# A change to a kernel

A Trainium2 kernel in Tile. Each change is traced through the code before it is run; then its result is given, and at the end why.

## The inputs

From the reference program:

~~~python
kernel_name = 'mk_recurrent_d1_jaxref_r4_487fc5'
def setup_inputs(seed: int=0):
    np.random.seed(seed)
    _w = jnp.asarray
    def _L0_attn_setup():
        import jax, jax.numpy as jnp
        import numpy as np
        HIDDEN = 512
        KEY = 512
        EPS = 1e-05
        key = jax.random.key(seed)
        k1, k2, k3 = jax.random.split(key, 3)
        B, S = (4, 512)
        x = jax.random.normal(k1, (B, S, HIDDEN), dtype=jnp.float32)
        bq = 1.0 / np.sqrt(HIDDEN)
        qkv = jax.random.uniform(k2, (HIDDEN, KEY * 3), minval=-bq, maxval=bq, dtype=jnp.float32)
        bo = 1.0 / np.sqrt(KEY)
        o_proj = jax.random.uniform(k3, (KEY, HIDDEN), minval=-bo, maxval=bo, dtype=jnp.float32)
        gamma = jnp.ones((HIDDEN,), dtype=jnp.float32)
        beta = jnp.zeros((HIDDEN,), dtype=jnp.float32)
        return {'x': x, 'qkv': qkv, 'o_proj': o_proj, 'gamma': gamma, 'beta': beta}
    _L0_attn_in = _L0_attn_setup()
    def _L0_ffn_setup():
        import jax, jax.numpy as jnp
        import numpy as np
        E, TOP_K, D, H = (8, 2, 512, 352)
        B, S = (2, 512)
        key = jax.random.key(seed)
        ks = jax.random.split(key, 8)
        x = jax.random.normal(ks[0], (B, S, D), dtype=jnp.float32)
        gate_w = jax.random.normal(ks[1], (E, D), dtype=jnp.float32) * (1.0 / np.sqrt(D))
        gate_b = jax.random.normal(ks[2], (E,), dtype=jnp.float32) * 0.01
        bias = jnp.zeros((E,), dtype=jnp.float32)
        w1 = jax.random.normal(ks[3], (E, H, D), dtype=jnp.float32) * (1.0 / np.sqrt(D))
        b1 = jax.random.normal(ks[4], (E, H), dtype=jnp.float32) * 0.01
        w2 = jax.random.normal(ks[5], (E, D, H), dtype=jnp.float32) * (1.0 / np.sqrt(H))
        b2 = jax.random.normal(ks[6], (E, D), dtype=jnp.float32) * 0.01
        return {'x': x, 'gate_w': gate_w, 'gate_b': gate_b, 'bias': bias, 'w1': w1, 'b1': b1, 'w2': w2, 'b2': b2}
    _L0_ffn_in = _L0_ffn_setup()
    _d = {'L0_attn_x': _L0_attn_in['x'], 'L0_attn_qkv': _L0_attn_in['qkv'], 'L0_attn_o_proj': _L0_attn_in['o_proj'], 'L0_attn_gamma': _L0_attn_in['gamma'], 'L0_attn_beta': _L0_attn_in['beta'], 'L0_ffn_gate_w': _L0_ffn_in['gate_w'], 'L0_ffn_gate_b': _L0_ffn_in['gate_b'], 'L0_ffn_bias': _L0_ffn_in['bias'], 'L0_ffn_w1': _L0_ffn_in['w1'], 'L0_ffn_b1': _L0_ffn_in['b1'], 'L0_ffn_w2': _L0_ffn_in['w2'], 'L0_ffn_b2': _L0_ffn_in['b2']}
    _x0 = _d['L0_attn_x']
    _d['L0_attn_x'] = jax.random.normal(jax.random.fold_in(jax.random.key(seed), 1), (2, 2048, 512), dtype=_x0.dtype)
    del _x0
    return _d
~~~

## The kernel

This version passes the check below. Parts that the changes do not touch are left out, as marked.

~~~python
import math
from contextlib import ExitStack
import concourse.bass as bass
import concourse.tile as tile
from concourse import mybir
from concourse.bass import ts
from concourse.masks import make_identity
from concourse._compat import with_exitstack
F32 = mybir.dt.float32
BF16 = mybir.dt.bfloat16
I32 = mybir.dt.int32
U16 = mybir.dt.uint16
# ... lines 13 to 16 left out
DRAM = bass.MemoryType.DRAM
P = 128
# ... lines 19 to 21 left out
def gated_attention_moe(
    ctx: ExitStack,
    tc: tile.TileContext,
    x: bass.AP,
    qkv_t: bass.AP,
    o_proj: bass.AP,
    gamma: bass.AP,
    beta: bass.AP,
    gate_wt: bass.AP,
    gate_b: bass.AP,
    gate_bias: bass.AP,
    w1_t: bass.AP,
    b1_t: bass.AP,
    w2_t: bass.AP,
    b2: bass.AP,
    out: bass.AP,
):
    nc = tc.nc
    B, S, D = x.shape
    E, _, H = w1_t.shape
    KEY = o_proj.shape[0]
    NT = B * S // P
    BT = 4
    TB = BT * P
    NB = NT // BT
    NBB = S // TB
    ND = D // P
    NK = KEY // P
    HCH = [(h, min(P, H - h)) for h in range(0, H, P)]
    NH = len(HCH)
    HL = HCH[-1][1]
    HALF = P // 2
    PAIRS = (2 * NT * P - E * 3 * HALF) // (2 * P)
    FULL = (2 * NT * P - E * HALF) // P
    NS = -(-((2 * NT * P + E * (HALF - 1)) // HALF) // 2)
    NSP = NS + NS % 2
    NM = NS - 2
    NJ = FULL + 2 * (NS - FULL)
    assert HL < P and HL % 32 == 0 and D == 512 and TB == 512
    AHEAD_OF_PAIRS = 7
    order = list(range(2 * PAIRS, 2 * PAIRS + AHEAD_OF_PAIRS)) + list(range(2 * PAIRS))
    order += list(range(len(order), NS))
    paired = range(AHEAD_OF_PAIRS, AHEAD_OF_PAIRS + 2 * PAIRS)
    assert paired.stop <= FULL
    xb = x.rearrange("b (n p) d -> p (b n) d", p=P)
    ob = out.rearrange("b (n p) d -> p (b n) d", p=P)
    dram = ctx.enter_context(tc.tile_pool(name="dram", bufs=1, space=DRAM))
    Q = P // 4
# ... lines 70 to 76 stand in the diff
    v_d = [dram.tile([P, BT, D], F32, name=f"v_d{b}") for b in range(NB)]
    zu_rows = zu_d.rearrange("(n p) d -> p n d", p=P)
    def to_planes(queue, dst, src):
        queue.dma_start(
            out=dst.rearrange("n j p e -> p (n j) e"),
            in_=src.rearrange("p n (j e) -> p (n j) e", j=4),
        )
    def from_planes(queue, dst, src):
        queue.dma_start(out=dst, in_=src.rearrange("n j (b i) e -> (j b) n (i e)", i=4))
    def turn_blocks(dst, src, rows="b i"):
        nc.vector.transpose(
            dst.rearrange(f"p c ({rows}) -> p i c b", i=4),
            src.rearrange("p (i c a) -> p i c a", i=4, a=Q),
        )
    y_rows = y_d.rearrange("(n p) d -> p n d", p=P)
    const = ctx.enter_context(tc.tile_pool(name="const", bufs=1))
    ident = const.tile([P, P], F32, name="ident")
    make_identity(nc, ident)
    gam = const.tile([P, ND], F32, name="gam")
    bet = const.tile([P, ND], F32, name="bet")
    posi = [const.tile([P, NT], I32, name=f"posi{k}") for k in range(2)]
    share = [const.tile([P, 1, NT], F32, name=f"share{k}") for k in range(2)]
    toki = const.tile([P, NSP], I32, name="toki")
    eidi = const.tile([P, NJ], I32, name="eidi")
    used = const.tile([P, 1], I32, name="used")
    b1sel = const.tile([P, NH, NJ], F32, name="b1sel")
    xscale = const.tile([P, NT], F32, name="xscale")
    xshift = const.tile([P, NT], F32, name="xshift")
    def rstd_of(pool, v, n, tag):
        def small(t):
            return pool.tile([P, BT, n], F32, name=f"{t}_{tag}", tag=f"{t}_{tag}")
        sd = small("sd")
        nc.scalar.activation(sd, v, AF.Sqrt)
        r = small("r")
        nc.vector.reciprocal(r, sd)
        c = small("c")
        nc.vector.tensor_tensor(c, r, r, ALU.mult)
        nc.vector.tensor_tensor(c, c, v, ALU.mult)
        nc.vector.tensor_scalar(c, c, -0.5, 1.5, ALU.mult, ALU.add)
        rr = small("rr")
        nc.vector.tensor_tensor(rr, r, c, ALU.mult)
        return rr
    wp = ctx.enter_context(ExitStack())
    stage_a = ExitStack()
    right = lambda st, **k: st.enter_context(tc.tile_pool(side="right", **k))
    psum = lambda st, **k: st.enter_context(tc.tile_pool(space=PSUM, **k))
    kp = right(stage_a, name="kp", bufs=BT)
    mp = right(stage_a, name="mp", bufs=1)
    stg = right(stage_a, name="stg", bufs=4)
    ps_p = psum(stage_a, name="ps_p", bufs=1)
    banks = [ps_p.tile([P, TB], F32, name=f"bank_{k}", tag=f"bank_{k}") for k in "abcd"]
    wqk = mp.tile([P, ND, D], F32, name="wqk")
    wvo = mp.tile([P, ND, D], F32, name="wvo")
    norm_a = ExitStack()
    xp = right(norm_a, name="xp", bufs=2)
    zp = right(norm_a, name="zp", bufs=BT)
    ztp = right(norm_a, name="ztp", bufs=1)
    zup = right(norm_a, name="zup", bufs=1)
    sm = right(norm_a, name="sm", bufs=2)
    ps_t = psum(norm_a, name="ps_t", bufs=2)
    ps_g = psum(norm_a, name="ps_g", bufs=1)
    z_all = zp.tile([P, BT, D], F32, name="z_all", bufs=1)
    z_own = zp.tile([P, BT, D], F32, name="z_own", bufs=1)
    xin = {}
    def load(b):
        xt = xp.tile([P, BT, D], F32, name=f"x_{b}", tag="x")
        for t in range(BT):
            queue = nc.scalar if b == 0 and t % 2 else nc.sync
            queue.dma_start(out=xt[:, t, :], in_=xb[:, b * BT + t, :])
        xin[b] = xt
    GW = P // ND
    gw = mp.tile([P, ND, GW], F32, name="gw")
    nc.vector.memset(gw, 0.0)
    b1s = const.tile([P, NH, E], F32, name="b1s")
    nc.vector.memset(b1s, 0.0)
    gb = mp.tile([P, E, 1], F32, name="gb")
    gbias = mp.tile([P, E, 1], F32, name="gbias")
    def fill_rows():
        for k in range(NM, NS):
            nc.sync.dma_start(out=y_rows[:, k, :], in_=xin[0][:, k - NM, :])
    def load_small():
# ... lines 158 to 169 stand in the diff
    w2p = wp.enter_context(tc.tile_pool(name="w2p", bufs=1, reuse_waits="tile"))
    raw = w1p.tile([P, E * ND * H], F32, name="raw", tag="w1")
    arena = w2p.tile([P, E * NH * D], F32, name="arena", tag="w2")
    w1 = []
    def load_w1(e):
        if e == 0:
            w1.append(w1p.tile([P, E, ND, H], F32, name="w1", tag="w1"))
        nc.sync.dma_start(
            out=w1[0][:, e, :, :], in_=w1_t[e].rearrange("(c p) h -> p c h", p=P)
        )
    srcs = [qkv_t[i * KEY : (i + 1) * KEY, :] for i in range(3)] + [o_proj]
    parts = [raw[:, ts(i, NK * D)].rearrange("p (c d) -> p c d", c=NK) for i in range(4)]
    def load_raw(c, pair):
        for i, queue in zip(pair, (nc.sync, nc.scalar)):
            cuts = (0, P, D) if c == 0 and i == 0 else (0, D)
            for at in (slice(*cut) for cut in zip(cuts, cuts[1:])):
                queue.dma_start(out=parts[i][:, c, at], in_=srcs[i][ts(c, P), at])
    def fold(dst, lhs, rhs, scale):
        pws = banks
        for c in range(NK):
            for r in range(ND):
                nc.tensor.matmul(
                    pws[r], lhsT=lhs[:, c, ts(r, P)], rhs=rhs[:, c, :],
                    start=(c == 0), stop=(c == NK - 1),
                )
        for r in range(ND):
            nc.scalar.mul(dst[:, r, :], pws[r], scale)
    def quarters(w):
        return [w[:, 2 * j : 2 * j + 2, ts(i, D // 2)] for i in range(2) for j in range(2)]
    def lhs_sums(s, w, parts=range(4)):
        a11, a12, a21, a22 = quarters(w)
        of = (a21, a22, ALU.add), (s[:, 0], a11, ALU.subtract), (a11, a21, ALU.subtract), (a12, s[:, 1], ALU.subtract)
        for k in parts:
            nc.vector.tensor_tensor(s[:, k], *of[k])
    def rhs_sums(t, w, parts=range(4)):
        b11, b21, b12, b22 = quarters(w)
        of = (b12, b11), (b22, t[:, 0]), (b22, b12), (b21, t[:, 1])
        for k in parts:
            nc.vector.tensor_tensor(t[:, k], *of[k], ALU.subtract)
    def fold_by_seven(dst, lhs, rhs, s, t, meanwhile):
        a11, a12, a21, a22 = quarters(lhs)
        b11, b21, b12, b22 = quarters(rhs)
        bank_a, bank_b, bank_c, bank_d = banks
        outs = dst.rearrange("p (g r) d -> p g r d", g=2)
        def whole(bank):
            return bank.rearrange("p (r d) -> p r d", r=2)
        def multiply(bank, x, y, start=False):
            for r in range(2):
                for c in range(2):
                    nc.tensor.matmul(
                        whole(bank)[:, r, :], lhsT=x[:, c, ts(r, P)], rhs=y[:, c, :],
                        start=(start and r + c == 0), stop=(c == 1), skip_group_check=True,
                    )
        def keep(i, j, bank, fifth=None):
            out = outs[:, i, :, ts(j, D // 2)]
# ... lines 225 to 231 left out
        fifth = stg.tile([P, TB], F32, name="p5_fold", tag="stg")
# ... lines 233 to 256 left out
    def norm_stats(b):
        xt = xin[b]
        mv = sm.tile([P, BT, 2], F32, name=f"mv_{b}", tag="mv")
        for t in range(BT):
            st = sm.tile([P, 6], F32, name=f"st_{b}_{t}", tag="st")
            nc.vector.bn_stats(st, xt[:, t, :])
            nc.vector.bn_aggr(mv[:, t, :], st)
# ... lines 264 to 271 left out
    def norm_rows(b):
# ... lines 273 to 285 left out
        nc.vector.tensor_copy(xscale[:, ts(b, BT)], rs[:, :, 0])
        nc.vector.scalar_tensor_tensor(
            xshift[:, ts(b, BT)], mv[:, :, 0], -1.0, rs[:, :, 0], ALU.mult, ALU.mult
        )
        ratios[b] = ratio
        if b >= BY_TE:
            to_planes(nc.sync, z_d[ts(b, BT)], z_all)
# ... lines 293 to 298 left out
    def turn_rows(b):
        if b >= BY_TE:
            zuts[b] = zup.tile([P, BT, D], F32, name=f"zuT_{b}", tag="zuT")
            from_planes(nc.sync, zuts[b], z_d[ts(b, BT)])
    def own_rows(b):
        for t in range(BT):
            dst, src = z_own[:, t, :], z_all[:, t, :]
            if b < BY_TE:
                dst = dst.rearrange("p (j c a) -> p c j a", j=4, c=ND)
                src = src.rearrange("p (c j a) -> p c j a", j=4, c=ND)
                own = ratios[b][:, t, :].unsqueeze(2).unsqueeze(3).to_broadcast([P, ND, 4, Q])
# ... lines 310 to 312 left out
    def store_rows(b):
        nc.sync.dma_start(out=zu_rows[:, ts(b, BT), :], in_=z_own)
    def keys(b):
        zT = ztp.tile([P, ND, TB], F32, name=f"zT_{b}", tag="zT")
        kT = kp.tile([P, ND, TB], F32, name=f"kT_{b}", tag="kT")
        if b < BY_TE:
            for c in range(ND):
                pt = ps_t.tile([P, TB], F32, name=f"pz_{b}_{c}", tag="pt")
                for t in range(BT):
                    nc.tensor.transpose(pt[:, ts(t, P)], z_all[:, t, ts(c, P)], ident)
                nc.scalar.copy(zT[:, c, :], pt)
        else:
            zuT = zuts.pop(b)
            for t in range(BT):
                turn_blocks(zT[:, :, ts(t, P)], zuT[:, t, :])
        def scaled(c):
            nc.scalar.activation(
                kT[:, c, :], zT[:, c, :], AF.Identity,
                scale=gam[:, c : c + 1], bias=bet[:, c : c + 1],
# ... lines 332 to 350 left out
    def score(b):
        zT = zts.pop(b)
        pg = ps_g.tile([P, TB], F32, name=f"pg_{b}", tag="pg")
# ... lines 354 to 359 left out
    def sum_scores(b):
        part = zp.tile([P, TB], F32, name=f"part_{b}", tag="part", bufs=1)
        nc.scalar.copy(part, pgs.pop(b))
        pgs[b] = part
    def keep_scores(b):
        part, ratio = pgs.pop(b), ratios.pop(b)
        pgt = ps_g.tile([P, BT, ND, GW], F32, name=f"pgt_{b}", tag="pgt")
        for t in range(BT):
            nc.tensor.transpose(
                pgt[:, t, :, :].rearrange("p c e -> p (c e)"), part[:, ts(t, P)], ident
# ... lines 370 to 374 left out
        nc.vector.tensor_tensor(
            sc[:, :, ts(b, BT)], sums,
            ratio.rearrange("p t o -> p o t").to_broadcast([P, E, BT]), ALU.mult,
        )
    def unit(b, u):
# ... lines 380 to 382 left out
        for c in range(ND):
            if u < ND:
                nc.tensor.matmul(
                    po, lhsT=wqk[:, c, ts(r, P)], rhs=kT[:, c, :],
                    start=(c == 0), stop=(c == ND - 1),
                )
            else:
                nc.tensor.matmul(
                    po, lhsT=kT[:, c, ts(r, P)], rhs=wvo[:, c, :],
                    start=(c == 0), stop=(c == ND - 1),
                )
        o = stg.tile([P, TB], F32, name=f"j_{b}_{u}", tag="stg")
# ... lines 395 to 399 left out
    NRAW = E * H // D
    HD = D // 2
    wsums, ksums = {}, {}
    areas = [arena[:, ts(i, ND * D)] for i in range(E * NH // ND)]
# ... lines 404 to 408 left out
    def key_sums(b):
        assert all(k != b for _, _, _, k in pending)
        s = ksums[b] = four(2 + b % 3)
        b11, b12, b21, b22 = (
            kts[b][:, 2 * i : 2 * i + 2, ts(j, HD)] for i in range(2) for j in range(2)
# ... lines 414 to 421 left out
        yield from ((0, k) for k in (1, 5, 2, 6))
# ... lines 423 to 427 left out
    def one_product(i, k):
        b, of_q = items[i]
        w, s, t = wqk if of_q else wvo, wsums["q" if of_q else "v"], ksums.get(b)
        a11, a12, a21, a22 = (w[:, 2 * j : 2 * j + 2, ts(i, HD)] for i in range(2) for j in range(2))
        b11, b12, b21, b22 = (
            kts[b][:, 2 * i : 2 * i + 2, ts(j, HD)] for i in range(2) for j in range(2)
        )
        if k == 2 and i in (first_late, first_late + 2):
            late_outs.append(kp.tile([P, ND * D], F32, name=f"so_{i}", tag="kT"))
        outs = (
            raw[:, ts(i % NRAW, ND * D)] if i < first_late
# ... lines 439 to 442 left out
        def multiply(bank, x, y, start=False):
            ps = bank.rearrange("p (r d) -> p r d", r=2)
            lhs, rhs = (x, y) if of_q else (y, x)
            for r in range(2):
                for c in range(2):
                    nc.tensor.matmul(
                        ps[:, r, :], lhsT=lhs[:, c, ts(r, P)], rhs=rhs[:, c, :],
                        start=(start and r + c == 0), stop=(c == 1), skip_group_check=True,
                    )
        def place(i, j):
            g, c = (i, j) if of_q else (j, i)
            return outs[:, g, :, ts(c, HD)]
        def whole(bank):
            return bank.rearrange("p (r d) -> p r d", r=2)
        def with_fifth(out, bank):
            nc.scalar.copy(out, whole(bank))
            deferred.append((made[0], nc.vector.tensor_tensor, (out, out, whole(FIFTH[i]), ALU.add)))
# ... lines 460 to 463 left out
        elif k == 5:
            multiply(bank_d, s[:, 0], t[:, 0], start=True)
            FIFTH[i] = stg.tile([P, TB], F32, name=f"p5_{i}", tag="stg")
# ... lines 467 to 491 left out
    GROUP = 8
    def route():
        with ExitStack() as rt:
            rp = rt.enter_context(tc.tile_pool(name="rp", bufs=1))
            hot = rt.enter_context(tc.tile_pool(name="hot", bufs=2))
# ... lines 497 to 522 left out
            nc.gpsimd.iota(half_i[:, :FULL], pattern=[[2, FULL]], base=0, channel_multiplier=0)
            nc.gpsimd.iota(
                half_i[:, FULL:], pattern=[[1, NJ - FULL]], base=2 * FULL, channel_multiplier=0
# ... lines 526 to 528 left out
            lane = counting("lane", [[1, Q], [Q, 4]], dt=BF16)
# ... lines 530 to 624 left out
            for k, past in enumerate(later):
# ... lines 626 to 632 left out
            def invert():
                at, which, k, t0 = groups.pop()
                for i in range(GROUP):
                    nc.tensor.matmul(
                        inv_p, lhsT=at[:, i, :], rhs=which[:, i, :, :],
                        start=(k == 0 and t0 + i == 0), stop=(k == 1 and t0 + i == NT - 1),
                    )
            for k, oh in enumerate((oh1, oh2)):
# ... lines 641 to 651 left out
                for t0 in range(0, NT, GROUP):
                    def along(v, n):
                        return v[:, t0 : t0 + GROUP].unsqueeze(2).to_broadcast([P, GROUP, n])
                    at = hot.tile([P, GROUP, P], BF16, name=f"at_{k}_{t0}", tag="at")
                    nc.vector.tensor_tensor(
                        at, lane.unsqueeze(1).to_broadcast([P, GROUP, P]),
# ... lines 658 to 669 left out
                    groups.append((at, which, k, t0))
# ... lines 671 to 688 left out
            for k in range(3):
# ... lines 690 to 695 left out
                begun.append(n)
# ... lines 697 to 708 left out
            for c in range(NH):
                nc.vector.tensor_tensor(
                    ge, mine_e, b1s[:, c, :].unsqueeze(1).to_broadcast(GS), ALU.mult
                )
                sum_e(b1sel[:, c, :])
# ... lines 714 to 722 left out
    def put(i, f, *args):
        between.setdefault(i, []).append((f, args))
# ... lines 725 to 728 left out
    for b in range(1, NB):
        at = begin[b]
        put(at, keys, b)
        put(at + 3, both, b)
        put(at + (4 if b == NB - 1 else 7), keep_scores, b)
# ... lines 734 to 745 left out
    in_order = ctx.enter_context(tc.manual_schedule())
    warm = ps_t.tile([P, TB], F32, name="warm", tag="pt")
# ... lines 748 to 773 left out
        key_sums(0)
    def rows_and_sums():
        norm_roots(1)
        norm_rows(1)
        weight_sums(wqk, "q")
    fold_by_seven(
        wvo, parts[2], parts[3], *fold_sums,
        [lambda: scale_some(2), lambda: scale_some(1), scale_last, rows_and_sums,
         lambda: score(0), lambda: sum_scores(0)],
    )
    weight_sums(wvo, "v")
    def pieces():
        n = 0
        for i, k in chain_of_products():
            if k is None:
                unit(*units.pop(next(j for j, (b, _) in enumerate(units) if b == SEVEN)))
                yield
                continue
            made[0] = n
            add_due()
            one_product(i, k)
            scale_next()
            n += 1
            if n * 4 // 7 > (n - 1) * 4 // 7:
                units.pop(0)
                yield
        while units:
            add_due(0)
            unit(*units.pop(0))
            while unstored:
                store(*unstored.pop(0))
            yield
    def sum_keys(i):
        b = i // (2 * ND) + 1
        if i == LAST:
            key_sums(SEVEN - 1)
        elif i % (2 * ND) == 4 and b < SEVEN - 1:
            if b == 1:
                scale_all()
            key_sums(b)
    projected = pieces()
    for i in range(LAST + 1):
        next(projected)
        for f, args in between.pop(i, []):
            f(*args)
        sum_keys(i)
    scale_all()
# ... lines 821 to 832 stand in the diff
    xhp = st.enter_context(tc.tile_pool(name="xhp", bufs=1))
    xs = xsp.tile([P, 4, D], F32, name="xs")
    xring = xhp.tile([P, 4, D], F32, name="xring")
    FIRST, SENT = 8, 6
    def gather(i):
        nc.gpsimd.indirect_dma_start(
            out=xs[:, (i + 1) % 4, :], out_offset=None, in_=zu_d,
            in_offset=bass.IndirectOffsetOnAxis(ap=toki[:, order[i] : order[i] + 1], axis=0),
        )
    w2_left = [4, 5, 6, 7, 0, 1, 2, 3]
    done = LAST
    W2_FROM = 2 * ND * (SEVEN - 1) + 4
    for n in route():
        for _ in range(n):
            next(projected)
            done += 1
            for f, args in between.pop(done, []):
                f(*args)
            sum_keys(done)
            if done >= W2_FROM:
                load_w2(w2_left.pop(0))
    att = ctx.enter_context(ExitStack())
    aks, aqs, avs = {}, {}, {}
    def fetch(store, pool, src, name, tag):
        def part(b, c):
            if c == 0:
                store[b] = pool().tile([P, src[b].shape[1], src[b].shape[2]], F32, name=f"{name}_{b}", tag=tag)
            nc.sync.dma_start(out=store[b][:, c, :], in_=src[b][:, c, :])
        return part
    def fetch_q(n, c):
        b, t = divmod(seq[2 * n] // 2, BT // 2)
        if c == 0:
            aqs[seq[2 * n] // 2] = qp2.tile([P, ND, 2 * P], F32, name=f"q2_{n}", tag="qT")
        half = slice(c * ND // 2, (c + 1) * ND // 2)
        nc.sync.dma_start(
            out=aqs[seq[2 * n] // 2][:, half, :], in_=qt_d[b][:, half, ts(t, 2 * P)]
        )
    assert B == 2 and NBB == 4
    seq = [t for t in reversed(range(NBB * BT))]
    seq += [NBB * BT + t for t in (8, 9, 0, 1, 6, 7, 2, 3, 4, 5, 10, 11, 12, 13, 14, 15)]
    assert all(seq[s] // 2 == seq[s + 1] // 2 for s in range(0, NT, 2))
    fetch_k = fetch(aks, lambda: kp2, kt_d, "k2", "kT")
    fetch_v = fetch(avs, lambda: vp, v_d, "v2", "v")
    NQ = 2
    early = [(fetch_q, 0, c) for c in range(2)]
# ... lines 878 to 889 stand in the diff
        assert k + n <= 4
        return slice(k, k + n)
    def turn(i, n=1):
# ... lines 893 to 899 stand in the diff
    def join(i):
        xT = xtp.tile([P, ND, P], F32, name=f"xT_{i}", tag="xT")
        turn_blocks(xT, xring[:, (i + 1) % 4, :], "i b")
        xts[i] = xT
    def places(i):
        if i < FULL:
            return [(slice(0, P), order[i])]
        return [(slice(k * HALF, (k + 1) * HALF), 2 * i - FULL + k) for k in range(2)]
    def expert(j, engine):
        return nc.values_load(
            eidi[0:1, j : j + 1], engines=[engine], min_val=0, max_val=E - 1,
            skip_runtime_bounds_check_because="a sum of E comparisons, the first of them true, less one",
        )
    def copy_w1(i):
        if i >= FULL:
            ev = expert(places(i)[1][1], mybir.EngineType.Activation)
            nc.scalar.copy(w1c, w1[0][:, bass.ds(ev, 1), :, :].rearrange("p o c h -> p (o c) h"))
    def copy_w2(i):
        if i >= FULL:
            ev = expert(places(i)[1][1], mybir.EngineType.DVE)
            for rows, c in ((P, slice(0, NH - 1)), (HL + 1, slice(NH - 1, NH))):
                nc.vector.tensor_copy(
                    w2c[:rows, c, :],
                    w2[:rows, bass.ds(ev, 1), c, :].rearrange("p o c d -> p (o c) d"),
                )
    def up(i):
        ev = experts[i] = expert(places(i)[0][1], mybir.EngineType.PE)
        xT = xts.pop(i)
        ph = ps_a.tile([P, TB], F32, name=f"ph_{i}", tag="a")[:, :H]
        for c in range(ND):
            rhs = [w1[0][:, bass.ds(ev, 1), c, :].rearrange("p o h -> p (o h)")]
            rhs += [w1c[:, c, :] for _ in places(i)[1:]]
            for k, (at, _) in enumerate(places(i)):
                nc.tensor.matmul(
                    ph[at, :], lhsT=xT[:, c, at], rhs=rhs[k],
                    start=(c == 0), stop=(c == ND - 1),
                )
        phs[i] = ph
    H2 = H // 2
    w1s, xsums = [], {}
    def w1_sums(e, i):
        if not w1s:
            w1s.append(wsp.tile([P, E, 4, ND // 2, H2], F32, name="w1s"))
        b11, b12, b21, b22 = (
            w1[0][:, e : e + 2, 2 * i : 2 * i + 2, ts(j, H2)] for i in range(2) for j in range(2)
        )
        t = [w1s[0][:, e : e + 2, k] for k in range(4)]
        x1, x2 = ((b12, b11), (b22, t[0]), (b22, b12), (b21, t[1]))[i]
        engine = nc.gpsimd if (e, i) == (0, 2) else nc.vector
        engine.tensor_tensor(t[i], x1, x2, ALU.subtract)
    def x_sums(i):
        q = wsp.tile([P, 3, ND // 2, P], F32, name=f"xs4_{i}", tag="xs4")
        (a11, a12), (a21, a22) = ([xts[i + k][:, 2 * j : 2 * j + 2] for j in range(2)] for k in range(2))
        s1, s2, s4 = (q[:, k] for k in range(3))
        for dst, x1, x2, op_ in (
            (s1, a21, a22, ALU.add), (a21, a11, a21, ALU.subtract),
            (s2, s1, a11, ALU.subtract), (s4, a12, s2, ALU.subtract),
        ):
            nc.vector.tensor_tensor(dst, x1, x2, op_)
        xsums[i] = s1, s2, a21, s4
    def up_pair(i):
        ev = experts[i] = experts[i + 1] = expert(order[i], mybir.EngineType.PE)
        (a11, a12), (_, a22) = ([xts[i + k][:, 2 * j : 2 * j + 2] for j in range(2)] for k in range(2))
        s1, s2, s3, s4 = xsums.pop(i)
        hs = [hu[:, (i + k + 1) % NHU, :H] for k in range(2)]
        (c11, c12), (c21, c22) = ([h[:, ts(j, H2)] for j in range(2)] for h in hs)
        def b(r, j):
            return lambda c: w1[0][:, bass.ds(ev, 1), 2 * r + c, ts(j, H2)]
        def t(k):
            return lambda c: w1s[0][:, bass.ds(ev, 1), k - 1, c, :]
        def made(x, y):
            ps = ps_a.tile([P, TB], F32, name="p7", tag="a")[:, :H2]
            for c in range(ND // 2):
                nc.tensor.matmul(
                    ps, lhsT=x[:, c], rhs=y(c).rearrange("p o h -> p (o h)"),
                    start=(c == 0), stop=(c == ND // 2 - 1),
                )
            return ps
        def add(out, x, y):
            nc.vector.tensor_tensor(out, x, y, ALU.add)
        nc.scalar.copy(c11, made(a11, b(0, 0)))
        p2 = made(a12, b(1, 0))
        add(c12, made(s2, t(2)), c11)
        add(c11, p2, c11)
        add(c21, made(s3, t(3)), c12)
        p5 = made(s1, t(1))
        add(c22, p5, c21)
        add(c12, p5, c12)
        add(c12, made(s4, b(1, 1)), c12)
        add(c21, made(a22, t(4)), c21)
        for k in range(2):
            del xts[i + k]
# ... lines 992 to 1006 stand in the diff
        ht = hts.pop(i)
        ev = experts.pop(i)
        py = ps_b.tile([P, D], F32, name=f"py_{i}", tag="b")
        for c, (_, hn) in enumerate(HCH):
            k = hn + 1 if c == NH - 1 else hn
            rhs = [w2[:k, bass.ds(ev, 1), c, :].rearrange("p o d -> p (o d)")]
            rhs += [w2c[:k, c, :] for _ in places(i)[1:]]
            for n, (at, _) in enumerate(places(i)):
                nc.tensor.matmul(
                    py[at, :], lhsT=ht[:k, c, at], rhs=rhs[n],
                    start=(c == 0), stop=(c == NH - 1),
                )
        pys[i] = py
    def keep_y(i, copy=nc.vector.tensor_copy):
        y = yp.tile([P, D], F32, name=f"y_{i}", tag="y")
        copy(y, pys.pop(i))
        nc.sync.dma_start(out=y_rows[:, order[i], :], in_=y)
    pys = {}
    sums_left = [(e, k) for e in range(0, E, 2) for k in range(4)]
    def experts_step(i):
# ... lines 1027 to 1038 stand in the diff
            at(gather, FIRST)
        if i + 1 not in xts:
# ... lines 1041 to 1073 stand in the diff
        if i + 2 in paired:
            x_sums(i + 2)
    widths, scored, halves, turned, sums, gates, outs = {}, {}, {}, {}, {}, {}, {}
    OUT = 4
    SCORED = (0, 1, 2, 3, 13, 14, 15)
    FAST = SCORED + (4,)
    def place(s):
        b, t = divmod(seq[s], BT)
        return b, t, b - b % NBB
    def begin_scores(s):
        b, t, first = place(s)
        widths[s] = [TB] * (b - first) + [(t + 1) * P]
        mx = sm.tile([P, NBB], F32, name=f"mx_{s}", tag="mx")
        nm = sm.tile([P, 1], F32, name=f"nm_{s}", tag="nm")
        scored[s] = mx, nm, []
    def room(s):
        longest = max(
            (place(k)[0] - place(k)[2]) * TB + (place(k)[1] + 1) * P for k in range(s % 4, NT, 4)
        )
        turned[s] = tp.tile([P, longest], F32, name=f"pT_{s}", tag=f"pT{s % 4}", bufs=1)
    def maximum(s, src, at):
        mx, _, pieces = scored[s]
        nc.vector.tensor_reduce(mx[:, len(pieces) : len(pieces) + 1], src, AX.X, ALU.max)
        pieces.append((src, at))
    def direct(s):
        return range(2 if s // 2 in SCORED else 0, len(widths[s]))
    def chunk_scores(s, j):
        b, t, first = place(s)
        w = widths[s][j]
        ps = ps_a.tile([P, TB], F32, name=f"ps_{s}_{j}", tag="a")
        for c in range(ND):
            nc.tensor.matmul(
                ps[:, :w], lhsT=aqs[seq[s] // 2][:, c, ts(t % 2, P)], rhs=aks[first + j][:, c, :w],
                start=(c == 0), stop=(c == ND - 1),
            )
        if first + j == b:
            nc.vector.tensor_tensor(ps[:, w - P : w], ps[:, w - P : w], keep, ALU.min)
        maximum(s, ps[:, :w], j * TB)
    kds = slice(0, ND // 2), slice(ND // 2, ND)
    qsums, bsums = {}, {}
    def query_sums(s, engine):
        q = qsums[s] = sq.tile([P, 4, ND // 2, P], F32, name=f"sq_{s}", tag="sq")
        (a11, a12), (a21, a22) = (
            [aqs[seq[s] // 2][:, d, ts(seq[s + i] % 2, P)] for d in kds] for i in range(2)
        )
        engine.tensor_tensor(q[:, 0], a21, a22, ALU.add)
        engine.tensor_tensor(q[:, 1], q[:, 0], a11, ALU.subtract)
        engine.tensor_tensor(q[:, 2], a11, a21, ALU.subtract)
        engine.tensor_tensor(q[:, 3], a12, q[:, 1], ALU.subtract)
    def block_sums(first, parts=(1, 2, 3, 4)):
        if 1 in parts:
            bsums[first] = kt.tile([P, 4, ND // 2, TB], F32, name=f"tk_{first}", tag="tk")
# ... lines 1126 to 1131 left out
    def fast_scores(s, pools, meanwhile=()):
        first = place(s)[2]
        (a11, a12), (a21, a22) = (
            [aqs[seq[s] // 2][:, d, ts(seq[s + i] % 2, P)] for d in kds] for i in range(2)
        )
        (b11, b12), (b21, b22) = ([aks[first + j][:, d, :] for j in range(2)] for d in kds)
        q, k = qsums.pop(s), bsums[first]
        (c11, c12), (c21, c22) = (
            [turned[s + i][:, ts(j, TB)].rearrange("p (j c a) -> p j c a", j=4, c=BT) for j in range(2)]
            for i in range(2)
        )
        meanwhile = list(meanwhile)
        count = [0]
        def made(x, y):
            pool, tag = pools[count[0] % len(pools)]
            count[0] += 1
            ps = pool.tile([P, TB], F32, name=f"p7_{s}_{count[0]}", tag=tag)
            for c in range(ND // 2):
                nc.tensor.matmul(
                    ps, lhsT=x[:, c], rhs=y[:, c], start=(c == 0), stop=(c == ND // 2 - 1)
                )
            return ps.rearrange("p (c j a) -> p j c a", j=4, c=BT)
        def add(out, x, y):
            nc.vector.tensor_tensor(out, x, y, ALU.add)
        def others(n):
            while meanwhile and n:
                f, *args = meanwhile.pop(0)
                f(*args)
                n -= 1
        p1 = made(a11, b11)
        if s == 2:
            nc.vector.tensor_copy(c11, p1)
        else:
            nc.scalar.copy(c11, p1)
        p2 = made(a12, b21)
        add(c12, made(q[:, 1], k[:, 1]), c11)
        add(c11, p2, c11)
        add(c21, made(q[:, 2], k[:, 2]), c12)
        p5 = made(q[:, 0], k[:, 0])
        add(c22, p5, c21)
        add(c12, p5, c12)
        others(1)
        add(c12, made(q[:, 3], b22), c12)
        maximum(s, turned[s][:, : 2 * TB], 0)
        others(1)
        add(c21, made(a22, k[:, 3]), c21)
        others(len(meanwhile))
    def end_scores(s):
        mx, nm, pieces = scored[s]
        nc.vector.tensor_reduce(nm, mx[:, : len(pieces)], AX.X, ALU.max, negate=True)
# ... lines 1182 to 1189 stand in the diff
                load_w2(w2_left.pop(0))
    while w2_left:
        load_w2(w2_left.pop(0))
    stage_a.close()
    yp = st.enter_context(tc.tile_pool(name="yp", bufs=2))
    sm = right(att, name="sm2", bufs=4)
    pairs_st = ExitStack()
    wsp = right(pairs_st, name="wsp", bufs=1)
    ps_b = psum(att, name="ps_b", bufs=3, reuse_waits="tile")
    ps_a = psum(att, name="ps_a", bufs=5, reuse_waits="tile")
    keep = sm.tile([P, P], F32, name="keep", tag="keep", bufs=1)
    nc.gpsimd.memset(keep, HUGE)
    nc.gpsimd.affine_select(
        out=keep, in_=keep, compare_op=ALU.is_ge, fill=-HUGE,
        base=0, pattern=[[-1, P]], channel_multiplier=1,
    )
    for i in range(NM):
        if i in paired:
            if (i - paired.start) % 2 == 0:
                pair_step(i)
            continue
        if i == paired.stop:
            pairs_st.close()
            right_st = lambda **k: right(reuse_waits="tile", **k)
            kp2 = right_st(st=att, name="kp2", bufs=NBB)
            qp2 = right_st(st=att, name="qp2", bufs=NQ)
            sq = right_st(st=att, name="sq", bufs=1)
            wcp = right_st(st=st, name="wcp", bufs=1)
            w1c = wcp.tile([P, ND, H], F32, name="w1c")
            w2c = wcp.tile([P, NH, D], F32, name="w2c")
        experts_step(i)
        if i < paired.start:
            if i + 1 == paired.start:
                join(i + 2)
                x_sums(i + 1)
        for _ in range(3):
            if i >= paired.stop and early:
                f, b, c = early.pop(0)
                f(b, c)
                if not early:
                    query_sums(0, nc.gpsimd)
    copy_w2(NM - DOWN)
    for s in range(2):
        begin_scores(s)
    for j in direct(0):
        chunk_scores(0, j)
    for i in range(NM, NM + DOWN + 2):
        experts_step(i)
    n_used = nc.values_load(used[0:1, 0:1], min_val=0, max_val=2 * NS)
    with tc.If(n_used > 2 * NM):
        for i in range(NM, NS):
            gather(i)
            turn(i)
            read_back(written)
            join(i)
# ... lines 1245 to 1251 stand in the diff
            keep_y(i)
    st.close()
    wp.close()
    left = lambda **k: att.enter_context(tc.tile_pool(reuse_waits="tile", **k))
    kt = left(name="kt", bufs=1)
    php = left(name="php", bufs=1)
    tp = left(name="tp", bufs=1)
    vp = left(name="vp2", bufs=NBB)
    cp = left(name="cp", bufs=1)
    op = left(name="op", bufs=2)
    def exponentials(s):
        _, nm, pieces = scored.pop(s)
        rs = sm.tile([P, NBB], F32, name=f"rs_{s}", tag="rs")
        sums[s], halves[s] = rs[:, : len(pieces)], []
        for j, (src, at) in enumerate(pieces):
            src_w = src.shape[1]
            end = at + src_w
            dst = turned[s][:, at:end]
            if src_w <= TB and not by_te(s):
                dst = dst.rearrange("p (j c a) -> p c j a", j=4, a=Q)
                src = src.rearrange("p (c j a) -> p c j a", j=4, a=Q)
            nc.scalar.activation(dst, src, AF.Exp, bias=nm, accum_out=rs[:, j : j + 1])
            if by_te(s):
                continue
            n = -(-src_w // TB)
            p_d = dram.tile([n, 4, P, src_w // n // 4], F32, name=f"p_d_{s}_{at}")
            to_planes(nc.scalar, p_d, turned[s][:, at:end].rearrange("p (n e) -> p n e", n=n))
            puT = php.tile([P, n, TB], F32, name=f"puT_{s}_{at}", tag=f"puT{n}", bufs=(2, 4)[n == 1])
            puT = puT[:, :, : src_w // n]
            from_planes(nc.sync, puT, p_d)
            halves[s] += [(puT[:, k, :], at + k * TB, src_w // n) for k in range(n)]
    def by_te(s):
        return sum(widths[s]) <= 3 * P
    def turn_p(s):
        n = sum(widths[s])
        pt = ps_a.tile([P, TB], F32, name=f"pt_{s}", tag="a")
        for k in range(n // P):
            nc.tensor.transpose(pt[:, ts(k, P)], turned[s][:, ts(k, P)], ident)
        nc.scalar.copy(turned[s][:, :n], pt[:, :n])
    def join_p(s):
        puT, k, w = halves[s].pop(0)
        turn_blocks(turned[s][:, k : k + w].rearrange("p (c q) -> p c q", q=P), puT)
    def values(s):
        po = ps_b.tile([P, D], F32, name=f"po_{s}", tag="b")
        product(po, s, 0, place_keys(s), slice(0, D))
        outs[s] = po
    def place_keys(s):
        return place(s)[1] + 1 + (place(s)[0] - place(s)[2]) * BT
    def product(dst, s, k0, k1, cols, start=True):
        first = place(s)[2]
        for k in range(k0, k1):
            nc.tensor.matmul(
                dst, lhsT=turned[s][:, ts(k, P)], rhs=avs[first + k // BT][:, k % BT, cols],
# ... lines 1305 to 1347 left out
    def bank(s, name):
        return ps_b.tile([P, D], F32, name=f"{name}_{s}", tag="b")
# ... lines 1350 to 1413 left out
    def gather_y(s):
        rows[s] = [op.tile([P, 2, D], F32, name=f"yg0_{s}", tag="yg0")]
        for i in range(2):
            rows[s].append(op.tile([P, D], F32, name=f"yg1_{s + i}", tag="yg1"))
            n = seq[s + i]
            for k, y in enumerate((rows[s][0][:, i, :], rows[s][-1])):
# ... lines 1420 to 1423 left out
    def gate(s):
        g, *ys = rows.pop(s)
        for i, y in enumerate(ys):
# ... lines 1427 to 1429 left out
            gates[s + i].append(g[:, i, :])
        nc.scalar.activation(g, g, AF.Silu)
    def attended(s):
        n = seq[s]
        o = outs[s] if s // 2 in FAST else op.tile([P, D], F32, name=f"o_{s}", tag="o", bufs=4)
        nc.scalar.activation(
            o, outs[s], AF.Identity, scale=sums[s], bias=xshift[:, n : n + 1]
# ... lines 1437 to 1476 left out
    ):
        for i, step in enumerate(steps):
            later.setdefault(step, []).append((f, b, (i + 1,)))
# ... lines 1480 to 1484 left out
    for s in range(NT + OUT + 2):
# ... lines 1486 to 1500 left out
        for k in range(NT):
            if k not in AHEAD:
                wait = 4 - k % 2 if k // 2 in FAST else 3
                if s == k + wait:
                    late.append((attended, k))
# ... lines 1506 to 1532 left out
        if s < NT and s % 2 == 0 and len(pair) == 2:
            pools = [(ps_a, "a")] * 5 + [(ps_b, "b"), (ps_a, "a")]
            if s < 3:
                pools = [(ps_b, "b")] * 3 + [(ps_a, "a")]
# ... lines 1537 to 1561 left out
        if s < NT:
            if s != 1:
                exponentials(s)
            if s % 2 == 0 and len(pair) == 2:
                maximum(s + 1, turned[s + 1][:, : 2 * TB], 0)
# ... lines 1567 to 1615 left out
def _layouts(i):
# ... lines 1617 to 1619 left out
    laid = {
# ... lines 1621 to 1629 left out
        "b1_t": a["L0_ffn_b1"].T,
        "w2_t": a["L0_ffn_w2"].transpose(0, 2, 1),
# ... lines 1632 to 1634 left out
def kernel(**inputs):
# ... lines 1636 to 1639 left out
    for name, a in _layouts(inputs).items():
        arrays[f"in_{name}_dram"] = a
        args.append(
            nc.dram_tensor(
# ... lines 1644 to 1647 left out
    args.append(nc.dram_tensor("out_0_dram", shape, F32, kind="ExternalOutput").ap())
# ... lines 1649 to 1652 left out
~~~

## The check

Each version is built for the chip and then run in the instruction-level simulator with its race detector on. The run must end, and the outputs must be finite and agree with the reference within bounds. A version can fail by a data race, a semaphore race, a deadlock, NaN or inf, wrong values, a read of memory that it has not written, or a refusal by the build. The simulator fills memory that was never written with NaN and refuses most reads of bytes that still belong to an earlier tile. Tile gives a tile its slot at its first write; tiles of one tag take their slots in the order in which the code first writes them, while other ready work may be reordered; a deadlock over slots is found when the kernel is built.

## Change 1, to the kernel above

~~~diff
--- before.py
+++ after.py
@@ -70,7 +70,6 @@
     zu_d = dram.tile([NT * P, D], F32, name="zu_d")
     z_d = dram.tile([NT, 4, P, P], F32, name="z_d")
     xs_d = dram.tile([NS, 4, P, P], F32, name="xs_d")
-    h_d = dram.tile([NS, 4, P, NH * Q], F32, name="h_d")
     y_d = dram.tile([NS * P, D], F32, name="y_d")
     kt_d = [dram.tile([P, ND, TB], F32, name=f"kt_d{b}") for b in range(NB)]
     qt_d = [dram.tile([P, ND, TB], F32, name=f"qt_d{b}") for b in range(NB)]
@@ -158,12 +157,8 @@
         nc.sync.dma_start(out=gam, in_=gamma)
         nc.sync.dma_start(out=bet, in_=beta)
         nc.sync.dma_start(out=gw[:, :, :E], in_=gate_wt.rearrange("(c p) e -> p c e", p=P))
-        for j in range(4):
-            n = min(NH, (H - j * NH * Q) // Q)
-            nc.sync.dma_start(
-                out=b1s[ts(j, Q), :n, :],
-                in_=b1_t[j * NH * Q : (j * NH + n) * Q, :].rearrange("(c a) e -> a c e", c=n),
-            )
+        for c, (h0, hn) in enumerate(HCH):
+            nc.sync.dma_start(out=b1s[:hn, c, :], in_=b1_t[h0 : h0 + hn, :])
         nc.sync.dma_start(out=gb[:, :, 0], in_=gate_b.to_broadcast([P, E]))
         nc.sync.dma_start(out=gbias[:, :, 0], in_=gate_bias.to_broadcast([P, E]))
     w1p = wp.enter_context(tc.tile_pool(name="w1p", bufs=1, reuse_waits="tile"))
@@ -821,12 +816,11 @@
     norm_a.close()
     w2 = arena.rearrange("p (e c d) -> p e c d", e=E, c=NH)
     def load_w2(e):
-        for j in range(4):
-            n = min(NH, (H - j * NH * Q) // Q)
-            nc.sync.dma_start(
-                out=w2[ts(j, Q), e, :n, :],
-                in_=w2_t[e, j * NH * Q : (j * NH + n) * Q, :].rearrange("(c a) d -> a c d", c=n),
-            )
+        full_rows = (NH - 1) * P
+        nc.sync.dma_start(
+            out=w2[:, e, : NH - 1, :], in_=w2_t[e, :full_rows, :].rearrange("(c p) d -> p c d", p=P)
+        )
+        nc.sync.dma_start(out=w2[:HL, e, NH - 1, :], in_=w2_t[e, full_rows:, :])
         nc.sync.dma_start(out=w2[HL : HL + 1, e, NH - 1, :], in_=b2[e : e + 1, :])
     st = ExitStack()
     xsp = st.enter_context(tc.tile_pool(name="xsp", bufs=1))
@@ -878,12 +872,12 @@
     early += [(fetch_k, b, c) for b in (2, 3, 0, 1) for c in range(ND)]
     early += [(fetch_q, 1, c) for c in range(2)]
     NHU = 4
-    DOWN = 4
+    DOWN = 3
     xtp = st.enter_context(tc.tile_pool(name="xtp", bufs=4))
-    hp = st.enter_context(tc.tile_pool(name="hp", bufs=4))
     htp = st.enter_context(tc.tile_pool(name="htp", bufs=1))
-    hu = htp.tile([P, NHU, NH * P], F32, name="hu")
-    huT = htp.tile([P, NHU, 4 * NH * Q], F32, name="huT")
+    hu = htp.tile([P, NHU, H], F32, name="hu")
+    NHT = 4
+    ht_all = htp.tile([P, NHT, NH, P], F32, name="ht_all")
     xts, phs, hts, experts = {}, {}, {}, {}
     def slots(i, n=1):
         k = (i + 1) % 4
@@ -893,7 +887,7 @@
         queue = nc.gpsimd if i < paired.start else nc.sync
         to_planes(queue, xs_d[i : i + n], xs[:, slots(i, n), :])
         written.append((nc.gpsimd if i < paired.start else nc.scalar, xring[:, slots(i, n), :], xs_d[i : i + n]))
-    written, written_h = [], []
+    written = []
     def read_back(which, but=0):
         while len(which) > but:
             from_planes(*which.pop(0))
@@ -992,15 +986,16 @@
     def send_h(i, n=1):
         if i in phs:
             nc.scalar.copy(hu[:, (i + 1) % NHU, :H], phs.pop(i))
-        to_planes(nc.gpsimd if n > 1 else nc.sync, h_d[i : i + n], hu[:, slots(i, n), :])
-        written_h.append((nc.scalar, huT[:, slots(i, n), :], h_d[i : i + n]))
     def join_h(i):
-        ht = hp.tile([P, NH, P], F32, name=f"ht_{i}", tag="ht")
-        turn_blocks(ht, huT[:, (i + 1) % NHU, :])
+        pt = ps_b.tile([P, TB], F32, name=f"pt_h_{i}", tag="b")
+        for c, (h0, hn) in enumerate(HCH):
+            nc.tensor.transpose(pt[:hn, ts(c, P)], hu[:, (i + 1) % NHU, h0 : h0 + hn], ident)
+        ht = ht_all[:, i % NHT]
         for c, (h0, hn) in enumerate(HCH):
             for at, j in places(i):
                 nc.scalar.activation(
-                    ht[:hn, c, at], ht[:hn, c, at], AF.Silu, bias=b1sel[:hn, c, j : j + 1]
+                    ht[:hn, c, at], pt[:hn, c * P + at.start : c * P + at.stop], AF.Silu,
+                    bias=b1sel[:hn, c, j : j + 1],
                 )
         hts[i] = ht
     def down(i):
@@ -1027,12 +1022,12 @@
         def at(f, k):
             if 0 <= i + k < NM:
                 f(i + k)
+        if i == paired.stop:
+            join_h(i - 2)
         if i != NM:
             at(copy_w2, -DOWN)
         if 0 <= i - DOWN - 1 < NM:
             keep_y(i - DOWN - 1, *[nc.scalar.copy] * (i < paired.start))
-        if i == paired.stop:
-            read_back(written_h)
         read_back(written, i < paired.stop + 2)
         at(turn, SENT)
         if i + FIRST >= 4:
@@ -1041,33 +1036,28 @@
             at(join, 1)
         for _ in range((2, 2, 1, 4, 3, 3, 1)[i] if 0 <= i < paired.start else 0):
             w1_sums(*sums_left.pop(0))
-        if i < FULL:
-            at(join_h, -2)
+        at(join_h, -1)
         at(up, 0)
         at(copy_w1, 1)
         at(send_h, 0)
-        if i >= FULL:
-            at(join_h, -2)
         at(down, -DOWN)
-        read_back(written_h, i < NM)
     def join_x(i):
         for k in range(2):
             join(i + k)
     def pair_step(i):
         read_back(written)
-        read_back(written_h)
         keep_y(i - DOWN - 1, nc.scalar.copy)
         turn(i + SENT, 2)
         for k in range(i + FIRST, min(i + FIRST + 2, NM)):
             gather(k)
+        for k in range(i - 2 if i > paired.start else i - 1, i):
+            join_h(k)
         if i > paired.start:
             join_x(i + 2)
         up_pair(i)
         if i == paired.start:
             join_x(i + 2)
         send_h(i, 2)
-        for k in range(2):
-            join_h(i - 2 + k)
         down(i - DOWN)
         keep_y(i - DOWN, nc.scalar.copy)
         down(i - DOWN + 1)
@@ -1182,8 +1172,7 @@
     for i in range(-SENT, 0):
         experts_step(i)
         if i == -1:
-            nc.gpsimd.memset(hu[:, :, H:], 0.0)
-            nc.gpsimd.memset(hu[:, :, H : H + 1], 1.0)
+            nc.gpsimd.memset(ht_all[HL : HL + 1, :, NH - 1, :], 1.0)
         for _ in range(min(2, len(units) - 1) if i < -1 else len(units)):
             next(projected)
             if w2_left:
@@ -1245,7 +1234,6 @@
             copy_w1(i)
             up(i)
             send_h(i)
-            read_back(written_h)
             join_h(i)
             copy_w2(i)
             down(i)
~~~

### Trace

**Step 1. The hunks.**
- `h_d` is removed from the DRAM pool.
- `load_small` loads `b1s[:hn, c, :]` from natural rows of `b1_t` instead of four planes.
- `load_w2` loads `w2[:, e, :2, :]`, `w2[:96, e, 2, :]` and the bias row 96.
- `DOWN` goes from 4 to 3; pool `hp` and tile `huT` go; `hu` shrinks to `[P, 4, 352]`; `ht_all` `[P, 4, 3, 128]` is added to `htp`.
- `written_h` goes.
- `send_h` only copies. `join_h` transposes on TensorE into `pt_h`, tag "b" of `ps_b`, and applies Silu from PSUM into `ht_all`.
- `experts_step` and `pair_step` move `join_h` one step earlier, with special cases at `paired.stop` and `paired.start`.
- The ones memset moves from `hu` to `ht_all[96:97, :, 2, :]`.
- The `If` block loses one `read_back`.

**Step 2. Constants.** NT = 32, E = 8, H = 352, and HCH = (0,128), (128,128), (256,96), so NH = 3 and HL = 96. PAIRS = (8192 - 1536)/256 = 26, FULL = 7680/128 = 60, NS = 68, NM = 66, NJ = 76, `paired` = 7..58 and `paired.stop` = 59.

**Step 3. Do the hidden-row orders agree?** `up` writes natural hidden columns, and `up_pair` writes the two 176-wide halves of `hu[..., :H]`. The transpose takes `hu[:, slot, h0:h0+hn]` to `pt[:hn, ts(c, P)]`, so partition p of chunk c is hidden row 128c + p. The bias is `b1sel[:hn, c, j]`, formed from `b1s`, which is now loaded as `b1_t[h0 : h0 + hn, :]`: the same order. `w2[:, e, :2, :]` uses `"(c p) d -> p c d"` over rows 0..255, and `w2[:HL, e, 2, :]` takes rows 256..351: the same order. `w1` is unchanged. All three permutations were dropped together.

**Step 4. Is every byte that `down` reads written?** In chunk 2, `down` reads `ht[:97, 2, at]`. Rows 0..95 come from the activation. Row 96 comes from `nc.gpsimd.memset(ht_all[HL : HL + 1, :, NH - 1, :], 1.0)`, at i == -1, for all four slots. The activation stops at `:hn` = 96, so later trips keep the ones. `w2` row 96 is the b2 DMA. Rows 97..127 are read by nobody: `copy_w2` uses `HL + 1` rows as well. For `hu`, each slot receives all 352 columns from `send_h` or from the four quarters c11..c22, and exactly those are transposed; no pad remains to be read. For `pt`, chunk 2 rows 96..127 are unwritten, but the activation reads only `pt[:hn, ...]`. Closed.

**Step 5. Are the operands legal?** The transposes are fp32 in and fp32 out, with 128 input partitions against a 128-row `ident`, and an output of [96,128] or [128,128] inside one 2 KiB bank. As the Trainium skill's page PSUM — Partial Sum Buffer says, several transposes packed into one bank are fine because nothing accumulates. ScalarE may read PSUM. The halves `c * P + at.start` lie in the free dimension, so at i = 60 they are columns 0..63 and 64..127 of each chunk, with j = 60 and 61; at i = 67, j = 74 and 75, below 76. The GpSimd memset goes to SBUF, starting at partition 96, and does not touch PSUM.

**Step 6. First trips with DOWN = 3.** Step 1: `join_h(0)`, `up(1)`. Step 3: `join_h(2)`, `up(3)`, `down(0)`. Step 4: `keep_y(0)`, `join_h(3)`, `down(1)`. Step 6: `keep_y(2)`, `join_h(5)`, `up(6)`, `down(3)`. For i = -6..-1 the guard `0 <= i + k < NM` keeps `join_h` silent, which matters because `ps_b` is opened only after that loop.

**Step 7. Pair trips.** At i = 7: `keep_y(3)`; `range(6, 7)` gives `join_h(6)`; `up_pair(7)`, `down(4)`, `keep_y(4)`, `down(5)`. At i = 9: `keep_y(5)`, `join_h(7)`, `join_h(8)`, `up_pair(9)`, `down(6)`, `keep_y(6)`, `down(7)`. At i = 57: `keep_y(53)`, joins 55 and 56, downs 54 and 55. No index is skipped or popped twice. `send_h(i, 2)` finds i absent from `phs` and does nothing, as `up_pair` already wrote `hu`.

**Step 8. Last trips.** Step 59: the new line `join_h(i - 2)` does 57, then `keep_y(55)`, `join_h(58)`, `up(59)`, `down(56)`. Step 65: `join_h(64)`, `down(62)`. Before step 66, `copy_w2(NM - DOWN)` is `copy_w2(63)`. Step 66: `keep_y(62)`, `join_h(65)`, `down(63)`. Step 67: `copy_w2(64)`, `keep_y(63)`, `down(64)`. Step 68: `copy_w2(65)`, `down(65)`. Step 69: `keep_y(65)`. Step 70 is empty here. The single `w2c` is refilled after the previous `down` that reads it; the first refill is `copy_w2(60)` at step 63, after `w2c` was made at 59.

**Step 9. Can an `ht_all` or `hu` slot be overwritten too early?** At i = 9 the live hts are 6, 7, 8 in slots 2, 3, 0. At step 59 they are 56, 57, 58 in slots 0, 1, 2. Slot reuse is four apart: `join_h(i + 4)` comes in the program after `down(i)`, and Tile orders the write behind the matmul read. For `hu` at i = 9, the joins read slots 0 and 1 and `up_pair(9)` writes 2 and 3. At i = 7, `join_h(6)` reads slot 3 and the pair writes 0 and 1. In the `If`, 66 and 67 use `ht_all` slots 2 and 3, last read by `down(62)` and `down(63)`.

**Step 10. Does sharing `ps_b` deadlock under the in-order schedule?** It has three banks, with `ps_a` holding the other five. At step 9: py5 is released by `keep_y(5)` first; pt7 and pt8 are released by their Silu activations, issued directly after their transposes; then py6, `keep_y(6)`, py7. Reuse after three always meets a tenant whose last reader was issued earlier. The tightest place is step 59: py55 is live when pt57 is written, then `keep_y(55)`, pt58, py56, where the fourth first write takes py55's bank, already copied. `keep_y(i - DOWN - 1)` precedes each new `down`. No release sits behind its waiter. The attention's early `chunk_scores(0, j)` uses tag "a" only.

**Step 11. PSUM collisions and removed traffic.** Each `pt` bank has TensorE writes and then ScalarE reads on one tile; Tile serialises them. The removed planes DMAs leave `written` intact, since `xs` still uses `read_back(written, ...)`. No printed line still names `huT`, `h_d`, `hp` or `written_h`; left-out lines cannot be checked for that.

**Step 12. Space and dtype.** The left side loses `hp` (6144 bytes), `huT` (6144) and 512 of `hu`, and gains 6144: a net shrinkage. `b1s` and `w2` DMAs are fp32 to fp32 on the sync queue, with equal shapes on both sides.

**Step 13. Forecast.** No fault was found in the printed lines. The riskiest new access is the `pt_h` tile in the three banks of tag "b"; it is closed by the activations directly behind the transposes and by `keep_y` preceding each `down`. The row of ones is closed by the memset over all four slots. What remains is the left-out code and builder limits. The version is expected to pass.

Verdict before the run: it passes the check (chance of passing: 90 in 100).

### Result

The version passed the check. It also gave the right result on a Trainium2 chip.

## Why change 1 passed

A near version deadlocked:

~~~text
DeadlockException: Deadlock detected!
Tile ph_66_4565 (needed by I-4550, BassTileConditionalBlock from kernel.py::1228) is waiting for a slot of tag 'a' of pool 'ps_a' (bufs=5); only 2 of that tag's slots are held (by ps_0_2_4470, ps_0_3_4476), but this control-flow block can't start until as many are free as its body uses.
If the tiles on a line above must be live at the same time, raise bufs= for their tag or give some of them another tag.
  line 1637, in kernel: with tile.TileContext(nc) as tc:
~~~

From that version to this one:

~~~diff
--- before.py
+++ after.py
@@ -988,5 +988,5 @@
             nc.scalar.copy(hu[:, (i + 1) % NHU, :H], phs.pop(i))
     def join_h(i):
-        pt = ps_a.tile([P, TB], F32, name=f"ph_{i}", tag="a")
+        pt = ps_b.tile([P, TB], F32, name=f"pt_h_{i}", tag="b")
         for c, (h0, hn) in enumerate(HCH):
             nc.tensor.transpose(pt[:hn, ts(c, P)], hu[:, (i + 1) % NHU, h0 : h0 + hn], ident)
~~~

The riskiest place is the new PSUM tile inside the last `with tc.If(n_used > 2 * NM):` block. Its body runs for i = 66 and 67. Before it, `chunk_scores(0, j)` for j = 2 and 3 takes two of the five slots of tag "a", and those scores are still held until the exponentials that come after the block. Three slots remain.

The rule comes from the message: the block "can't start until as many are free as its body uses". In the near version `up` and `join_h` both draw on tag "a", so the body writes four such tiles, one more than is free. The holders `ps_0_2_4470` and `ps_0_3_4476` wait for later code, so the build deadlocks. The named `ph_66_4565` may be either tile, since the near `join_h` reuses the name `ph_{i}`.

Here `pt = ps_b.tile([P, TB], F32, name=f"pt_h_{i}", tag="b")` leaves the body two "a" tiles, which fit in three. In `ps_b` no score is held: every earlier `pt` is read by its activations and every `py` by its `keep_y` before the block. The body's four "b" tiles on three banks follow one another, and this run builds. How the builder counts such reuse is not printed.

The trace in hindsight. The forecast was right. Step 10 decided it: it put the risk on the banks of `ps_b` and walked the releases correctly. It reached only half of the real risk. It noted that "The attention's early `chunk_scores(0, j)` uses tag "a" only" but did not count the tiles of the conditional block: two "a" tiles against three free slots, and four "b" tiles on three empty banks.

One clause of step 1 is not exact: in `pair_step` the joins of `i - 2` and `i - 1` stay in the same trip and move from after `send_h` to before `up_pair`; only the join in `experts_step` moves one step earlier. Step 7 lists the pair trips correctly.

Step 11 leaves names in left-out lines open; the build settles that. The run also settles the order of hidden rows in step 3, the row of ones in step 4, and the slot reuse in step 9.

To carry over. When a change adds a PSUM tile to a helper that also runs inside a `tc.If` body, count the body's tiles per tag against the slots left free by tiles held across the block, as well as the release order in the straight-line loop.
